# A change to a kernel

A Trainium2 kernel in raw Bass. Each change is traced through the code before it is run; then its result is given, and at the end why.

## The inputs

From the reference program:

~~~python
kernel_name = 'mk_xattn_ffn_d2_seqx_r4_4503e3'
~~~

The reference program's inputs, by name, type and shape:

~~~text
x: float32 [2, 512, 512]
ctx_2048: float32 [2, 1024, 512]
L0_ffn_gate_w: float32 [8, 512]
L0_ffn_w1: float32 [8, 512, 1024]
L0_ffn_w2: float32 [8, 1024, 512]
L0_ffn_w3: float32 [8, 512, 1024]
L1_xattn_Wq: float32 [512, 512]
L1_xattn_bq: float32 [512]
L1_xattn_Wkv: float32 [512, 1024]
L1_xattn_bkv: float32 [1024]
L1_xattn_Wp: float32 [512, 512]
L1_xattn_bp: float32 [512]
L1_ffn_w_gate: float32 [2048, 512]
L1_ffn_w_up: float32 [2048, 512]
L1_ffn_w_down: float32 [512, 2048]
L1_ffn_ln_weight: float32 [2048]
~~~

## The kernel

This version passes the check below. Parts that the changes do not touch are left out, as marked.

~~~python
from contextlib import ExitStack
import concourse.bass as bass
from concourse import mybir
F32 = mybir.dt.float32
BF16 = mybir.dt.bfloat16
F16 = mybir.dt.float16
I16 = mybir.dt.int16
I32 = mybir.dt.int32
U8 = mybir.dt.uint8
ALU = mybir.AluOpType
ACT = mybir.ActivationFunctionType
X = mybir.AxisListType.X
BYTES = {F32: 4, I32: 4, BF16: 2, F16: 2, I16: 2, U8: 1}
P = 128
B, SQ, SK, D = 2, 512, 1024, 512
H, HD = 16, 32
T = B * SQ
NT = T // P
NC = B * SK // P
KC = D // P
E, EH = 8, 1024
EC = EH // P
SLOTS = 2 * T // P + E - 1
FI = 2048
FC = FI // P
UNITS = B * H
QT, KT = SQ // P, SK // P
# ... lines 28 to 31 left out
KBLK, QBLK = 4, 4
KROW = KBLK * HD
VROW = KROW + 2
QROW = QBLK * HD
K3 = 3 * HD
K2 = 2 * HD
MAGIC = 12582912.0
# ... lines 39 to 44 left out
LN_EPS, RMS_EPS = 1e-5, 1e-6
CONSTS = 13
LN_STEPS = 3 * NT + 6
# ... lines 48 to 52 left out
def at(u):
    return u + 1
def past(u, n):
    return not isinstance(u, int) or u >= n
def within(u, n):
    return not isinstance(u, int) or u < n
def sweep(eng, n, body):
    for u in range(2):
        body(u, u, 0, u == 0, u == n - 1)
    pairs = max((n - 3) // 2, 0)
    if pairs:
        with eng.Fori(1, pairs + 1) as i:
            body(2 * i, 0, i, False, False)
            body(2 * i + 1, 1, i, False, False)
    for u in range(2 + 2 * pairs, n):
        body(u, u % 2, u // 2, False, u == n - 1)
def sweep4(eng, n, body):
    for u in range(4):
        body(u, u, 0, u == 0, u == n - 1)
    with eng.Fori(1, n // 4 - 1) as i:
        for a in range(4):
            body(4 * i + a, a, i, False, False)
    for u in range(n - 4, n):
        body(u, u % 4, u // 4, False, u == n - 1)
# ... lines 77 to 84 left out
def program(nc, x, ctx_in, gate_w, w1, w2, w3, Wq, bq, Wkv, bkv, Wp, bp, w_gate, w_up, w_down, ln_w, out):
    with ExitStack() as stack:
        def sem(name):
            return stack.enter_context(nc.semaphore(name))
        ARENA = 207 * 1024
        arena = stack.enter_context(nc.sbuf_tensor("arena", [P, ARENA], U8))
        scores = stack.enter_context(nc.psum_tensor("scores", [P, 4 * 512], F32))
        bank4 = stack.enter_context(nc.psum_tensor("bank4", [P, 512], F32))
        bank5 = stack.enter_context(nc.psum_tensor("bank5", [P, 512], F32))
        bank6 = stack.enter_context(nc.psum_tensor("bank6", [P, 512], F32))
        bank7 = stack.enter_context(nc.psum_tensor("bank7", [P, 512], F32))
        class Region:
            def __init__(self, start, end=ARENA):
                self.at, self.end = start, end
            def take(self, dtype, *shape):
                n = BYTES[dtype]
                for s in shape:
                    n *= s
                view = arena[:, self.at:self.at + n].bitcast(dtype)
                self.at += (n + 31) // 32 * 32
                assert self.at <= self.end, "the region is full"
                names = "abcdef"[:len(shape)]
                if len(shape) > 1:
                    sizes = {names[i]: shape[i] for i in range(len(shape))}
                    view = view.rearrange(f"p ({' '.join(names)}) -> p {' '.join(names)}", **sizes)
                return view
        kst_d = nc.dram_tensor("kst_d", (H, K3, B * SK), BF16, kind="Internal").ap()
        qst_d = nc.dram_tensor("qst_d", (H, K3, T), BF16, kind="Internal").ap()
        xs_d = nc.dram_tensor("xs_d", (SLOTS * P, D), F32, kind="Internal").ap()
        tern_d = nc.dram_tensor("tern_d", (3, P, FI * D // P), BF16, kind="Internal").ap()
        v_d = nc.dram_tensor("v_d", (NC, P, D), F32, kind="Internal").ap()
# ... lines 116 to 121 stand in the diff
        idb = keep.take(BF16, P)
        mask_q = keep.take(BF16, P)
        mask_k = keep.take(BF16, P)
        tri = keep.take(BF16, P)
        ones = keep.take(BF16, P)
        iota_e = keep.take(F32, E)
        iota_s = keep.take(F32, SLOTS + 1)
        stats = keep.take(F32, NT, 6)
        mv = keep.take(F32, NT, 2)
        std0 = keep.take(F32, NT)
        ln_t = keep.take(F32, 6, NT)
        wsums = keep.take(F32, NC, 3)
# ... lines 134 to 168 stand in the diff
        kA = [ra.take(BF16, KT, P) for _ in range(4)]
        kC = [ra.take(BF16, KT, P) for _ in range(4)]
        qA = [ra.take(BF16, QT, P) for _ in range(4)]
# ... lines 172 to 179 stand in the diff
        mparts = ra.take(BF16, QT, 2)
        osum = ra.take(F32, QT, HD)
        rl = ra.take(F32, QT)
        rm = Region(base)
        wbuf = [(rm.take(F32, 2, KC, EH), rm.take(F32, EC, D)) for _ in range(2)]
# ... lines 185 to 257 left out
        def context_parts(u):
            rows = kvrow.rearrange("p b h t c -> p b h (t c)")
            view = rows[:, bass.ds(u // KT, 1), :, bass.ds((u % KT) * KROW, KBLK * HD)]
            return view.rearrange("p b h (c d) -> p (b h) c d", d=HD)
# ... lines 262 to 267 left out
        w_rows = [w_gate, w_up, w_down.rearrange("o (c n) -> (o c) n", n=D)]
        def by_head(row):
            return row.rearrange("p (h d) -> p h d", h=H)
        def each(col, shape):
            return col.rearrange("p (n o) -> p n o", o=1).broadcast_to([P] + shape)
        x_t = x.rearrange("b (t p) d -> p (b t) d", p=P)
# ... lines 274 to 281 stand in the diff
        smax_done, max_done, m_step = sem("smax_done"), sem("max_done"), sem("m_step")
        st_done, exp_done, p1_done, p2_done = (sem(n) for n in ("st_done", "exp_done", "p1_done", "p2_done"))
        pv_done, oread_done, o_done = (sem(n) for n in ("pv_done", "oread_done", "o_done"))
        att_added = sem("att_added")
        gw_loaded, xs_zeroed = sem("gw_loaded"), sem("xs_zeroed")
# ... lines 287 to 308 left out
        p_ready = sem("p_ready")
        pT_in = [sem(f"pT_in{i}") for i in range(PBUF)]
# ... lines 311 to 317 stand in the diff
        lnw_loaded = sem("lnw_loaded")
        wT_in, wdT_in, bp_added = (sem(n) for n in ("wT_in", "wdT_in", "bp_added"))
# ... lines 320 to 324 left out
        stored = sem("stored")
# ... lines 326 to 361 stand in the diff
                sp.dma_start_transpose(qA[a], qrow[:, b, h].rearrange("p t c -> p (t c)")).then_inc(kq_in[a], 16)
            def stage_copies(u):
                a, k = u % 4, u // 4
                b, h = divmod(u, H)
                sp.wait_ge(kq_in[a], 32 * (k + 1))
                sp.dma_start(kC[a][0:K2], kA[a][0:K2]).then_inc(kq_copied[a], 16)
                sp.dma_start(qC[a][0:K2], qA[a][HD:HD + K2]).then_inc(kq_copied[a], 16)
# ... lines 369 to 372 left out
            for u in range(UNITS):
# ... lines 374 to 379 stand in the diff
            with sp.register("expert") as expert:
                def load_slot(u, a, k, first, last):
                    sp.reg_load(expert, slot_e[0:1, bass.ds(u, 1)])
                    e = sp.snap(expert)
                    if past(u, 2):
                        sp.wait_ge(xs_turned, at(u - 2))
                    if not first:
                        sp.dma_start(xsin[a], xs_d[bass.ds(u * P, P), :]).then_inc(xs_loaded[a], 16)
# ... lines 388 to 434 left out
        def _(pool):
# ... lines 436 to 452 left out
            made(pool.iota(iota_e, pattern=[[1, E]], base=0, channel_multiplier=0, allow_small_or_imprecise_dtypes=True))
# ... lines 454 to 482 stand in the diff
                    pool.wait_ge(v_made, 3 * (g - 1))
                pool.dma_start(vchunk[a], v_d[tiles].rearrange("t p d -> p t d")).then_inc(v_back, 16)
                pool.wait_ge(v_back, 16 * (g + 1))
                pool.tensor_tensor(vchunk[a], vchunk[a], vinv.rearrange("p (o d) -> p o d", o=1).broadcast_to([P, 4, D]), ALU.mult).then_inc(v_made, 1)
                pool.wait_ge(v_made, 3 * g + 1)
                pool.tensor_scalar(vchunk[a], vchunk[a], MAGIC, None, ALU.add).then_inc(v_made, 1)
                pool.wait_ge(v_made, 3 * g + 2)
                pool.tensor_scalar(vint[:, tiles], vchunk[a], MAGIC, None, ALU.subtract).then_inc(v_made, 1)
            pool.wait_ge(scattered, 16 * 2 * NT)
            pool.wait_ge(w_mean, 3)
# ... lines 493 to 544 left out
            for h in range(H):
                bias_head(h)
                if h == 0:
                    pool.wait_ge(wp_loaded, 32)
                    pool.wait_ge(ln_step, 3 * LN_STEPS)
                if h < NT:
                    pool.tensor_tensor(xres[:, h], xres[:, h], bp_row, ALU.add).then_inc(bp_added, 1)
# ... lines 552 to 554 left out
                pool.tensor_tensor(hball[:, t], hball[:, t], lnw, ALU.mult).then_inc(fy_done, 1)
# ... lines 556 to 601 stand in the diff
                    pe.wait_ge(kq_in[b], 32 * (k + 1))
                if past(u, 1) or t >= 2:
                    pe.wait_ge(max_done, QT * u + t - 1)
# ... lines 605 to 609 left out
                pe.matmul(scores[:, s + 512 + n - P:s + 512 + n], idb, mask_q, start=False, stop=True).then_inc(smax_done, 1)
            def turn_m(u, b):
                pe.wait_ge(m_step, 2 * u + 2)
                view = bank6[:].bitcast(BF16)
# ... lines 614 to 616 left out
            def st(u, a, k, first, r):
                if k == 0:
                    pe.wait_ge(kq_copied[a], 32 * (r + 1))
# ... lines 620 to 627 stand in the diff
                qa, qc = qA[a].rearrange("p t n -> p (t n)"), qC[a].rearrange("p t n -> p (t n)")
                pe.matmul(bank[:, 0:w], kA[a][:, k], qa[:, SQ - w:SQ], start=True, stop=False)
                ins = pe.matmul(bank[:, 0:w], kC[a][0:K2 + 2, k], qc[0:K2 + 2, SQ - w:SQ], start=False, stop=not diag)
# ... lines 631 to 743 left out
            def turn_q(u, a, first):
# ... lines 745 to 747 left out
                for g, bank in enumerate((bank4, bank5)):
                    view = bank[:].bitcast(BF16)
# ... lines 750 to 774 left out
            def a1_pv(h, a, t, first):
                i = t % PBUF
                bank = (bank6, bank7)[a]
# ... lines 778 to 806 left out
            def turn_o(t):
# ... lines 808 to 811 left out
                bank = (bank4, bank5)[t % 2]
# ... lines 813 to 829 left out
            def turn_x4(t):
# ... lines 831 to 837 left out
                view = x4_bank(t)[:].bitcast(BF16)
# ... lines 839 to 856 left out
            def turn_hidden(t):
# ... lines 858 to 860 left out
                for g in range(2):
                    if t:
                        pe.wait_ge(fhT_ready, 2 * (t - 1) + g + 1)
                    view = scores[:, 1024 + g * 512:1536 + g * 512].bitcast(BF16)
# ... lines 865 to 878 left out
            for t in range(NT):
                pe.wait_ge(fhT_ready, 2 * t + 2)
                bank = (bank6, bank7)[t % 2]
# ... lines 882 to 891 left out
        def _(act):
            act.dma_start(wkv, Wkv.rearrange("(k p) n -> p k n", p=P)).then_inc(wkv_loaded, 16)
            act.dma_start(bkv_row, bkv.partition_broadcast(P)).then_inc(wkv_loaded, 16)
            def copy_ctx(u, a):
# ... lines 896 to 951 stand in the diff
            def att_unit(u, a, k, first, last):
                b = (a + 1) % 4
                for g in range(4):
                    for j in (2 * g, 2 * g + 1):
# ... lines 956 to 958 left out
                        act.activation(eP[:, OFF[j]:OFF[j] + WID[j]], (bank4, bank5)[j % 2][:, 0:WID[j]], ACT.Exp, scale=SCALE).then_inc(exp_done, 1)
                    if not first:
                        act.wait_ge(pv_done, 4 * (u - 1) + g + 1)
                    if g == 3 and not last:
                        copy_m(u + 1, b)
# ... lines 964 to 970 stand in the diff
                for t in range(NT):
                    act.wait_ge(turned, at(t))
                    act.activation(dst[:, :, t * P:(t + 1) * P], banks[t % 2][:].rearrange("p (c n) -> p c n", c=KC), ACT.Copy).then_inc(ready, 1)
            std(2)
            copy_rows(XT, xn_turned, xT_ready, (bank4, bank5))
            act.wait_ge(r_step, 2)
            act.activation(r8[1], r8[0], ACT.Exp).then_inc(r_exp, 1)
# ... lines 978 to 1022 left out
            def half(g):
# ... lines 1024 to 1043 left out
            for t in range(NT):
                for q in range(4):
# ... lines 1046 to 1053 left out
                    act.activation(sgb[:, q * 512:(q + 1) * 512], scores[:, (q % 2) * 512:(q % 2) * 512 + 512], ACT.Silu, scale=gscale[:, 0, t:t + 1]).then_inc(fsilu_done, 1)
# ... lines 1055 to 1061 left out
            root(7, std0[:, half(1)], fsm[:, 0, half(1)])
            for t in range(len(HIDDEN_TURNS), NT):
# ... lines 1064 to 1123 stand in the diff
                            lambda: dve.tensor_tensor(tmp[:, 2], var, tmp[:, 1], ALU.mult),
                            lambda: dve.tensor_tensor(tmp[:, 3], tmp[:, 2], std, ALU.add),
                            lambda: dve.reciprocal(tmp[:, 4], tmp[:, 3]),
                            lambda: dve.tensor_scalar(tmp[:, 1], tmp[:, 4], 2.0, None, ALU.mult)):
                    ins().then_inc(step, 1)
                    n += 1
                    dve.wait_ge(step, n)
                return n
            def tile_stats(j, t):
                dve.bn_stats(stats[:, t], xres[:, t]).then_inc(ln_step, 1)
                dve.wait_ge(ln_step, LN_STEPS * j + 2 * t + 1)
                dve.bn_aggr(mv[:, t], stats[:, t]).then_inc(ln_step, 1)
            def layer_norm(j, dst):
                n = LN_STEPS * j + 2 * NT
                dve.wait_ge(ln_step, n)
                dve.tensor_scalar(ln_t[:, 0], mv[:, :, 1], LN_EPS, None, ALU.add).then_inc(ln_var, 1)
                dve.wait_ge(ln_var, j + 1)
                n = rsqrt(ln_t[:, 0], std0, ln_t, (ln_std, j + 1), ln_step, n)
                dve.scalar_tensor_tensor(ln_t[:, 5], mv[:, :, 0], -1.0, ln_t[:, 1], ALU.mult, ALU.mult).then_inc(ln_step, 1)
                n += 1
                dve.wait_ge(ln_step, n)
# ... lines 1145 to 1178 stand in the diff
                if t == 0 and past(u, 1):
                    dve.wait_ge(m_step, 2 * u)
                dve.reduce_max(mx[:, t:t + 1], scores[:, s:s + 512 + (t + 1) * P], X).then_inc(max_done, 1)
            def split_m(u, first):
                dve.wait_ge(max_done, QT * u + QT)
# ... lines 1184 to 1226 left out
            for t in range(NT):
                dve.tensor_tensor(by_head(xres[:, t]), by_head(xres[:, t]), oatt[:, t // QT, :, t % QT], ALU.add).then_inc(att_added, 1)
                dve.wait_ge(att_added, at(t))
                tile_stats(1, t)
# ... lines 1231 to 1236 stand in the diff
                ins.then_inc(r_step, 1)
                n += 1
# ... lines 1239 to 1276 left out
            r(dve.tensor_tensor(cmp, te[2].rearrange("p (o e) -> p o e", o=1).broadcast_to([P, SLOTS + 1, E]),
                                each(iota_s, [SLOTS + 1, E]), ALU.is_le))
            r(dve.tensor_reduce(slot_f, cmp, X, ALU.add))
            r(dve.tensor_scalar(slot_e, slot_f, float(E - 1), None, ALU.min))
# ... lines 1281 to 1287 stand in the diff
                dve.tensor_copy(xsT[a].rearrange("p c n -> p (c n)"), bank6[:, :]).then_inc(xsT_ready, 1)
            def slot(u, a, k, first, last):
                for half in range(2):
                    if not first:
                        dve.wait_ge(h_turned, 2 * (u - 1) + half + 1)
                    dve.wait_ge(silu_done, 2 * u + half + 1)
                    dve.wait_ge(up_done, 4 * u + 2 * half + 2)
                    dve.tensor_tensor(hb[:, half * 512:half * 512 + 512], scores[:, 1024 + half * 512:1536 + half * 512],
                                      sg[:, half * 512:half * 512 + 512], ALU.mult).then_inc(h_done, 1)
# ... lines 1297 to 1334 left out
            def read_scores(h, a, t, first):
# ... lines 1336 to 1338 left out
                for half in range(2):
                    s = half * 1024
                    dve.wait_ge(s_done, 2 * n + half + 1)
                    dve.tensor_scalar(ssb[i][:, s:s + 1024], scores[:, s:s + 1024], nsq[:, bass.ds(h, 1), t], None, ALU.mult, ALU.min,
                                      accum_out=nmx[i][:, half:half + 1]).then_inc(s_read, 1)
            def finish_head(h, a):
                bank = (bank6, bank7)[a]
# ... lines 1346 to 1379 left out
            def half(g):
# ... lines 1381 to 1502 left out
~~~

## The check

Each version is built for the chip and then run in the instruction-level simulator with its race detector on. The run must end, and the outputs must be finite and agree with the reference within bounds. A version can fail by a data race, a semaphore race, a deadlock, NaN or inf, wrong values, a read of memory that it has not written, or a refusal by the build. The simulator fills memory that was never written with NaN and refuses most reads of bytes that still belong to an earlier tile. The race detector takes semaphore waits and drains, with what follows from them, as order. Queue order serves between TensorE's matmuls and transposes, except in the row-tile case below; on another engine it does not order a compute instruction's write after an earlier compute instruction's read, whatever the distance. It also counts as data races, when nothing orders them, two engines on one PSUM bank and 32-partition quadrant, reads included; two matmuls from different row tiles of one tiling mode into one bank and quadrant; and two Pool instructions in which different Q7 cores both read or both write the same 16 partitions, the cores being counted from each operand's start partition. A wait on an engine's compute instruction covers its earlier compute instructions. Most reads of SBUF or PSUM bytes last written under another tensor's name are refused, padding included.

## Change 1, to the kernel above

~~~diff
--- before.py
+++ after.py
@@ -116,6 +116,7 @@
         ys_d = nc.dram_tensor("ys_d", (SLOTS * P, D), F32, kind="Internal").ap()
         keep = Region(0)
         xres = keep.take(F32, NT, D)
+        vint_at = keep.at
         vint = keep.take(BF16, NC, D)
         svrow = keep.take(F32, D)
         idf = keep.take(F32, P)
@@ -134,35 +135,40 @@
         wst = keep.take(F32, 5, 3)
         base = keep.at
         consts_made = sem("consts_made")
-        x_loaded = [sem(f"x_loaded{b}") for b in range(B)]
+        x_loaded = [sem(f"x_loaded{j}") for j in range(2)]
         wkv_loaded = sem("wkv_loaded")
-        ctx_loaded = [sem(f"ctx_loaded{a}") for a in range(2)]
+        ctx_loaded = [sem(f"ctx_loaded{a}") for a in range(4)]
         ctx_turned, ctxT_ready = sem("ctx_turned"), sem("ctxT_ready")
         c1_done, cr_done, c2_done, c3_done = (sem(n) for n in ("c1_done", "cr_done", "c2_done", "c3_done"))
         k_proj, v_proj, kf_done, vf_done = (sem(n) for n in ("k_proj", "v_proj", "kf_done", "vf_done"))
         k_step, kd_done = sem("k_step"), sem("kd_done")
         kq_done, kqr_done, krow_ready = (sem(n) for n in ("kq_done", "kqr_done", "krow_ready"))
-        k_turned, kT_ready = sem("k_turned"), sem("kT_ready")
+        kT_in = [sem(f"kT_in{a}") for a in range(2)]
         kst_stored = [sem(f"kst_stored{a}") for a in range(2)]
         ones_set = sem("ones_set")
-        v_step, all_reduced, v_stored, v_back, v_made = (
-            sem(n) for n in ("v_step", "all_reduced", "v_stored", "v_back", "v_made"))
+        v_step, all_reduced, v_back, v_made = (sem(n) for n in ("v_step", "all_reduced", "v_back", "v_made"))
+        v_stored = [sem(f"v_stored{a}") for a in range(2)]
+        vam_step = sem("vam_step")
         rk = Region(base)
         kvrow = rk.take(BF16, B, H, KT, KROW)
         after_kvrow = rk.at
         wkv = rk.take(F32, KC, 2 * D)
+        krow = [rk.take(BF16, H, 3, HD) for _ in range(2)]
+        kTbuf = [rk.take(BF16, 3 * HD * H // P, P) for _ in range(2)]
         bkv_row = rk.take(F32, 2 * D)
-        cin = [rk.take(F32, D) for _ in range(2)]
+        cin = [rk.take(F32, D) for _ in range(4)]
         cT = [rk.take(F32, KC, P) for _ in range(2)]
         cr = rk.take(F32, D)
         kf, kx, kr, kd, kqr = (rk.take(F32, H, HD) for _ in range(5))
         kam, ks, kinv = (rk.take(F32, H) for _ in range(3))
-        krow = [rk.take(BF16, H, 3, HD) for _ in range(2)]
-        kTbuf = [rk.take(BF16, H, P) for _ in range(2)]
-        vf = rk.take(F32, NC, D)
         wpiece = [rk.take(F32, 3, D) for _ in range(2)]
-        zero = rk.take(F32, D)
-        vam = kf.rearrange("p a b -> p (a b)")
+        after_kv = rk.at
+        spare = Region(vint_at)
+        zero = spare.take(F32, D)
+        vam = spare.take(F32, D)
+        qr_late = spare.take(F32, QT, D)
+        vabs = spare.take(F32, D)
+        assert spare.at <= vint_at + 2 * NC * D
         ra = Region(after_kvrow)
         qrow = ra.take(BF16, B, H, QT, QROW)
         vst = [ra.take(BF16, KT, VROW) for _ in range(2)]
@@ -172,8 +178,10 @@
         qC = [ra.take(BF16, QT, P) for _ in range(4)]
         oatt = ra.take(F32, B, H, QT, HD)
         xn0 = oatt.rearrange("p b h t d -> p (b h t d)").rearrange("p (t d) -> p t d", t=NT)
-        qr = Region(ra.at).take(F32, NT, D)
+        qr = Region(ra.at).take(F32, QT, D)
         eP = ra.take(F32, NP)
+        assert ra.at >= after_kv
+        vf = Region(ra.at).take(F32, 2, D)
         p1 = ra.take(F16, NP)
         p2 = ra.take(F16, NP)
         mx = ra.take(F32, QT)
@@ -274,8 +282,7 @@
         out_t = out.rearrange("b (t p) d -> p (b t) d", p=P)
         ctx_t = ctx_in.rearrange("b (t p) d -> (b t) p d", p=P)
         ln_step, ln_var, ln_std = sem("ln_step"), sem("ln_var"), sem("ln_std")
-        qs12, qs_r, qs3 = (sem(n) for n in ("qs12", "qs_r", "qs3"))
-        qrow_ready = sem("qrow_ready")
+        qs_step = sem("qs_step")
         v_in = [sem(f"v_in{a}") for a in range(2)]
         kq_in, kq_copied = ([sem(f"{n}{a}") for a in range(4)] for n in ("kq_in", "kq_copied"))
         m_turned, m_ready = sem("m_turned"), sem("m_ready")
@@ -311,7 +318,7 @@
         av_done, a_post = sem("av_done"), sem("a_post")
         o_turned, oT_ready, o_proj, o_added = (sem(n) for n in ("o_turned", "oT_ready", "o_proj", "o_added"))
         wpiece_loaded = [sem(f"wpiece_loaded{a}") for a in range(2)]
-        wpiece_done, wsum_done, w_mean = (sem(n) for n in ("wpiece_done", "wsum_done", "w_mean"))
+        wpiece_done, w_mean = (sem(n) for n in ("wpiece_done", "w_mean"))
         w_in = [sem(f"w_in{a}") for a in range(2)]
         w_step, tern_made = sem("w_step"), sem("tern_made")
         tern_stored = [sem(f"tern_stored{a}") for a in range(2)]
@@ -326,36 +333,52 @@
         block = stack.enter_context(nc.Block())
         @block.sync
         def _(sp):
+            k_rows = kst_d.rearrange("h r n -> (h r) n").rearrange("(m p) n -> p m n", p=P)
+            def load_ctx(u):
+                if u >= 4:
+                    sp.wait_ge(ctx_turned, u - 3)
+                    sp.wait_ge(c1_done, u - 3)
+                    sp.wait_ge(cr_done, u - 3)
+                sp.dma_start(cin[u % 4], ctx_t[u]).then_inc(ctx_loaded[u % 4], 16)
+            def load_pieces(u):
+                if u >= 2:
+                    sp.wait_ge(wpiece_done, u - 1)
+                for w in range(3):
+                    sp.dma_start(wpiece[u % 2][:, w], w_rows[w][u * P:(u + 1) * P, :]).then_inc(wpiece_loaded[u % 2], 16)
+            def load_x(t):
+                if t >= 2:
+                    sp.wait_ge(ln_step, 2 * (t - 1))
+                sp.dma_start(xres[:, t], x_t[:, t]).then_inc(x_loaded[t % 2], 16)
             def store_v(u):
-                sp.wait_ge(vf_done, at(u))
-                sp.dma_start(v_d[bass.ds(u, 1)].rearrange("t p d -> p (t d)"), vf[:, bass.ds(u, 1)].rearrange("p u d -> p (u d)")).then_inc(v_stored, 16)
-            def load_ctx(u, a, k, first, last):
-                if past(u, 2):
-                    sp.wait_ge(ctx_turned, at(u - 2))
-                    sp.wait_ge(c1_done, at(u - 2))
-                    sp.wait_ge(cr_done, at(u - 2))
-                sp.dma_start(cin[a], ctx_t[bass.ds(u, 1)].rearrange("a p d -> p (a d)")).then_inc(ctx_loaded[a], 16)
-                if past(u, 2):
-                    sp.wait_ge(wpiece_done, at(u - 2))
-                for w in range(3):
-                    sp.dma_start(wpiece[a][:, w], w_rows[w][bass.ds(u * P, P), :]).then_inc(wpiece_loaded[a], 16)
-                if past(u, 2):
+                sp.wait_ge(vf_done, u + 1)
+                sp.dma_start(v_d[u], vf[:, u % 2]).then_inc(v_stored[u % 2], 16)
+            def turn_k(u):
+                sp.wait_ge(krow_ready, u + 1)
+                if u >= 2:
+                    sp.wait_ge(kst_stored[u % 2], 16 * (u // 2))
+                sp.dma_start_transpose(kTbuf[u % 2], krow[u % 2].rearrange("p h c d -> p (h c d)")).then_inc(kT_in[u % 2], 16)
+            for u in range(2):
+                load_ctx(u)
+            for u in range(NC):
+                if u + 2 < NC:
+                    load_ctx(u + 2)
+                if u % 2 == 0:
+                    load_x(u // 2)
+                load_pieces(u)
+                if u >= 2:
                     store_v(u - 2)
-            sweep(sp, NC, load_ctx)
-            for b in range(B):
-                sp.dma_start(xres[:, b * QT:(b + 1) * QT, :], x_t[:, b * QT:(b + 1) * QT, :]).then_inc(x_loaded[b], 16)
+                    turn_k(u - 2)
             for u in (NC - 2, NC - 1):
                 store_v(u)
+                turn_k(u)
             sp.wait_ge(consts_made, CONSTS + 1)
-            for s in range(SLOTS):
-                sp.dma_start(xs_d[s * P:(s + 1) * P, :], zero).then_inc(xs_zeroed, 16)
-            sp.wait_ge(qrow_ready, 1)
-            for a in range(2):
-                sp.wait_ge(kst_stored[a], 16 * (NC // 2))
-            sp.wait_ge(ones_set, 6)
             def stage_turned(u):
                 a, k = u % 4, u // 4
                 b, h = divmod(u, H)
+                if b == 0:
+                    sp.wait_ge(qs_step, 4 + 2 * (h // (H // 2)))
+                else:
+                    sp.wait_ge(ones_set, 11)
                 if u >= 4:
                     sp.wait_ge(st_done, KT * (u - 3))
                 sp.dma_start_transpose(kA[a], kvrow[:, b, h].rearrange("p t c -> p (t c)")).then_inc(kq_in[a], 16)
@@ -374,6 +397,10 @@
                 if u + 1 < UNITS:
                     stage_turned(u + 1)
                 stage_copies(u)
+                if 2 <= u < 2 + SLOTS:
+                    sp.dma_start(xs_d[(u - 2) * P:(u - 1) * P, :], zero).then_inc(xs_zeroed, 16)
+            for a in range(2):
+                sp.wait_ge(kst_stored[a], 16 * (NC // 2))
             sp.wait_ge(att_added, NT)
             sp.dma_start(gw[0:E, :], gate_w).then_inc(gw_loaded, 16)
             sp.wait_ge(r_step, R_STEPS)
@@ -454,29 +481,44 @@
             made(pool.iota(iota_s, pattern=[[1, SLOTS + 1]], base=0, channel_multiplier=0, allow_small_or_imprecise_dtypes=True))
             assert n == CONSTS
             pool.memset(zero, 0.0).then_inc(consts_made, 1)
-            def store_k(u, a, k, first, last):
-                pool.wait_ge(kT_ready, 2 * u + 2)
-                pool.dma_start(kst_d[:, :, bass.ds(u * P, P)].rearrange("h r n -> r h n"), kTbuf[a][0:K3]).then_inc(kst_stored[a], 16)
-            sweep(pool, NC, store_k)
-            pool.wait_ge(v_step, 1)
-            pool.partition_all_reduce(svrow, vam, P, bass.bass_isa.ReduceOp.absmax).then_inc(all_reduced, 1)
-            pool.wait_ge(all_reduced, 1)
-            pool.wait_ge(wsum_done, 1)
-            pool.partition_all_reduce(wst[:, 1], wst[:, 0], P, bass.bass_isa.ReduceOp.add).then_inc(all_reduced, 1)
-            pool.wait_ge(all_reduced, 2)
-            pool.wait_ge(qrow_ready, 1)
+            k_rows = kst_d.rearrange("h r n -> (h r) n").rearrange("(m p) n -> p m n", p=P)
+            for u in range(NC):
+                pool.wait_ge(kT_in[u % 2], 16 * (u // 2 + 1))
+                pool.dma_start(k_rows[:, :, u * P:(u + 1) * P], kTbuf[u % 2]).then_inc(kst_stored[u % 2], 16)
+            pool.wait_ge(consts_made, CONSTS + 1)
+            pool.wait_ge(ln_step, LN_STEPS)
             for a in range(4):
                 pool.memset(kC[a][K2:K2 + 2].rearrange("p t n -> p (t n)"), 1.0).then_inc(ones_set, 1)
                 pool.wait_ge(ones_set, a + 1)
             for a in range(2):
                 pool.memset(vst[a][:, :, KROW:VROW], 1.0).then_inc(ones_set, 1)
+                pool.wait_ge(ones_set, 5 + a)
+            for a in range(2):
+                pool.wait_ge(kst_stored[a], 16 * (NC // 2))
+            rows = xn0[:, QT:NT].rearrange("p t (h d) -> p t h d", h=H)
+            rest = qr_late.rearrange("p t (h d) -> p t h d", h=H)
+            parts = qrow[:, 1].rearrange("p h t (c d) -> p t h c d", d=HD)
+            pool.tensor_copy(parts[:, :, :, 1], rows).then_inc(ones_set, 1)
+            pool.wait_ge(ones_set, 7)
+            pool.tensor_copy(parts[:, :, :, 3], rows).then_inc(ones_set, 1)
+            pool.tensor_tensor(rest, rows, parts[:, :, :, 1], ALU.subtract).then_inc(ones_set, 1)
+            pool.wait_ge(ones_set, 9)
+            pool.tensor_copy(parts[:, :, :, 2], rest).then_inc(ones_set, 1)
+            pool.wait_ge(ones_set, 10)
+            pool.tensor_tensor(parts[:, :, :, 0], rest, parts[:, :, :, 2], ALU.subtract).then_inc(ones_set, 1)
+            pool.wait_ge(vam_step, NC + 1)
+            pool.partition_all_reduce(svrow, vam, P, bass.bass_isa.ReduceOp.absmax).then_inc(all_reduced, 1)
+            pool.wait_ge(all_reduced, 1)
+            pool.wait_ge(qs_step, 7)
+            pool.partition_all_reduce(wst[:, 1], wst[:, 0], P, bass.bass_isa.ReduceOp.add).then_inc(all_reduced, 1)
+            pool.wait_ge(all_reduced, 2)
             pool.wait_ge(r_step, R_STEPS)
             pool.wait_ge(xs_zeroed, 16 * SLOTS)
             for t in range(NT):
                 for j in range(2):
                     pool.indirect_dma_start(xs_d, bass.IndirectOffsetOnAxis(ap=posi[:, j, t:t + 1], axis=0), xn[:, t, :], None).then_inc(scattered, 16)
             pool.wait_ge(scattered, 16 * 2 * NT)
-            pool.wait_ge(v_step, 3)
+            pool.wait_ge(v_step, 2)
             for g in range(NC // 4):
                 a, tiles = g % 2, slice(4 * g, 4 * g + 4)
                 if g >= 2:
@@ -556,46 +598,33 @@
         @block.tensor
         def _(pe):
             pe.wait_ge(consts_made, CONSTS)
-            def turn_k(u, a):
-                pe.wait_ge(krow_ready, at(u))
-                if past(u, 1):
-                    pe.wait_ge(kT_ready, 2 * u)
-                for g, bank in enumerate((bank4, bank5)):
-                    view = bank[:].bitcast(BF16)
-                    for h in range(8):
-                        ins = pe.transpose(view[0:K3, h * P:(h + 1) * P],
-                                           krow[a][:, 8 * g + h].rearrange("p c d -> p (c d)"), idb)
-                    ins.then_inc(k_turned, 1)
             def turn_ctx(u, a, k):
                 pe.wait_ge(ctx_loaded[a], 16 * (k + 1))
-                if past(u, 1):
-                    pe.wait_ge(ctxT_ready, at(u - 1))
+                if past(u, 2):
+                    pe.wait_ge(ctxT_ready, at(u - 2))
                 for c in range(KC):
-                    ins = pe.transpose(bank6[:, c * P:(c + 1) * P], cin[a][:, c * P:(c + 1) * P], idf)
+                    ins = pe.transpose((bank6, bank4)[a % 2][:, c * P:(c + 1) * P], cin[a][:, c * P:(c + 1) * P], idf)
                 ins.then_inc(ctx_turned, 1)
             def kv_tile(u, a, k, first, last):
                 if first:
                     turn_ctx(0, 0, 0)
                 if not last:
-                    turn_ctx(u + 1, 1 - a, k + a)
+                    turn_ctx(u + 1, (a + 1) % 4, k + (a + 1) // 4)
                 pe.wait_ge(ctxT_ready, at(u))
                 if first:
                     pe.wait_ge(wkv_loaded, 32)
-                else:
-                    pe.wait_ge(kf_done, at(u - 1))
+                if past(u, 2):
+                    pe.wait_ge(kf_done, at(u - 2))
+                s = 1024 * (a % 2)
                 for c in range(KC):
-                    ins = pe.matmul(scores[:, 0:D], cT[a][:, c], wkv[:, c, 0:D], start=c == 0, stop=c == KC - 1)
+                    ins = pe.matmul(scores[:, s:s + D], cT[a % 2][:, c], wkv[:, c, 0:D], start=c == 0, stop=c == KC - 1)
                 ins.then_inc(k_proj, 1)
-                if not first:
-                    pe.wait_ge(vf_done, at(u - 1))
+                if past(u, 2):
+                    pe.wait_ge(vf_done, at(u - 2))
                 for c in range(KC):
-                    ins = pe.matmul(scores[:, D:2 * D], cT[a][:, c], wkv[:, c, D:2 * D], start=c == 0, stop=c == KC - 1)
+                    ins = pe.matmul(scores[:, s + D:s + 2 * D], cT[a % 2][:, c], wkv[:, c, D:2 * D], start=c == 0, stop=c == KC - 1)
                 ins.then_inc(v_proj, 1)
-                if not first:
-                    turn_k(u - 1, 1 - a)
-                if last:
-                    turn_k(u, a)
-            sweep(pe, NC, kv_tile)
+            sweep4(pe, NC, kv_tile)
             def smax(u, b, t, k):
                 s = 1024 * (t % 2)
                 if t == 0:
@@ -620,8 +649,8 @@
                     pe.wait_ge(m_ready, at(u))
                 if not (first and k < 2):
                     pe.wait_ge(exp_done, KT * u + k - 1)
-                else:
-                    pe.wait_ge(kT_ready, 2 * NC)
+                elif k == 0:
+                    pe.wait_ge(ones_set, 6)
                 bank = (bank4, bank5)[k % 2]
                 w = WID[k]
                 diag = k >= HALF
@@ -896,56 +925,66 @@
                 if past(u, 2):
                     act.wait_ge(v_proj, at(u - 2))
                 act.wait_ge(ctx_turned, at(u))
-                act.activation(cT[a].rearrange("p c n -> p (c n)"), bank6[:, :], ACT.Copy).then_inc(ctxT_ready, 1)
-            def first_part(u, a):
+                act.activation(cT[a % 2].rearrange("p c n -> p (c n)"), (bank6, bank4)[a % 2][:, :], ACT.Copy).then_inc(ctxT_ready, 1)
+            def first_part(u, a, j):
+                if past(u, 2):
+                    act.wait_ge(kT_in[a % 2], 16 * j)
                 act.wait_ge(kd_done, at(u))
-                act.activation(krow[a][:, :, 0], kd, ACT.Copy).then_inc(kq_done, 1)
+                act.activation(krow[a % 2][:, :, 0], kd, ACT.Copy).then_inc(kq_done, 1)
             def second_part(u, a):
                 act.wait_ge(kqr_done, at(u))
-                act.activation(krow[a][:, :, 1], kqr, ACT.Copy).then_inc(kq_done, 1)
+                act.activation(krow[a % 2][:, :, 1], kqr, ACT.Copy).then_inc(kq_done, 1)
+            def abs_v(u):
+                act.wait_ge(vf_done, u + 1)
+                act.wait_ge(vam_step, u + 1)
+                act.activation(vabs, vf[:, u % 2], ACT.Abs).then_inc(c2_done, 1)
             def kv_tile(u, a, k, first, last):
                 if first:
                     copy_ctx(0, 0)
                 if not last:
-                    copy_ctx(u + 1, 1 - a)
+                    copy_ctx(u + 1, (a + 1) % 4)
                 if not first:
-                    first_part(u - 1, 1 - a)
+                    first_part(u - 1, (a - 1) % 4, 2 * k + (a - 1) // 2)
                 act.wait_ge(ctx_loaded[a], 16 * (k + 1))
                 parts = context_parts(u)
                 act.activation(parts[:, :, 0:3:2], cin[a].rearrange("p (h o d) -> p h o d", h=H, o=1).broadcast_to([P, H, 2, HD]),
                                ACT.Copy).then_inc(c1_done, 1)
                 if not first:
-                    second_part(u - 1, 1 - a)
+                    second_part(u - 1, (a - 1) % 4)
                 act.wait_ge(cr_done, at(u))
                 act.activation(parts[:, :, 1], by_head(cr), ACT.Copy).then_inc(c2_done, 1)
+                if last:
+                    std(1)
                 if not first:
-                    copy_kT(u - 1, 1 - a, k - 1 + a)
+                    abs_v(u - 1)
+                act.wait_ge(wpiece_loaded[a % 2], 48 * (2 * k + a // 2 + 1))
+                for w in range(3):
+                    ins = act.activation(wpiece[a % 2][:, w], wpiece[a % 2][:, w], ACT.Abs, accum_out=wsums[:, u, w:w + 1])
+                ins.then_inc(wpiece_done, 1)
                 if last:
-                    first_part(u, a)
+                    first_part(u, a, 2 * k + a // 2)
                     second_part(u, a)
-                    copy_kT(u, a, k)
-            def copy_kT(u, a, k):
-                if past(u, 2):
-                    act.wait_ge(kst_stored[a], 16 * k)
-                for g, bank in enumerate((bank4, bank5)):
-                    act.wait_ge(k_turned, 2 * u + g + 1)
-                    act.activation(kTbuf[a][0:K3, 8 * g:8 * g + 8].rearrange("p h n -> p (h n)"),
-                                   bank[:].bitcast(BF16)[0:K3, :], ACT.Copy).then_inc(kT_ready, 1)
-            act.preload_act_table(ACT.Copy)
-            sweep(act, NC, kv_tile)
+                    abs_v(u)
             def std(n):
                 act.wait_ge(ln_var, n)
                 act.activation(std0, ln_t[:, 0], ACT.Sqrt).then_inc(ln_std, 1)
-            std(1)
-            act.wait_ge(all_reduced, 1)
-            for b in range(B):
-                act.wait_ge(ln_step, LN_STEPS - NT + (b + 1) * QT)
-                rows = xn0[:, b * QT:(b + 1) * QT].rearrange("p t (h d) -> p t h d", h=H)
-                parts = qrow[:, b].rearrange("p h t (c d) -> p t h c d", d=HD)
-                for blk in (1, 3):
-                    act.activation(parts[:, :, :, blk], rows, ACT.Copy).then_inc(qs12, 1)
-                act.wait_ge(qs_r, b + 1)
-                act.activation(parts[:, :, :, 2], qr[:, b * QT:(b + 1) * QT].rearrange("p t (h d) -> p t h d", h=H), ACT.Copy).then_inc(qs12, 1)
+            act.preload_act_table(ACT.Copy)
+            for u in range(NC):
+                kv_tile(u, u % 4, u // 4, u == 0, u == NC - 1)
+            act.preload_act_table(ACT.Exp)
+            rows = xn0[:, 0:QT].rearrange("p t (h d) -> p t h d", h=H)
+            parts = qrow[:, 0].rearrange("p h t (c d) -> p t h c d", d=HD)
+            rest = qr.rearrange("p t (h d) -> p t h d", h=H)
+            act.wait_ge(ln_step, LN_STEPS - NT + QT)
+            for g in range(2):
+                hs = slice(g * H // 2, (g + 1) * H // 2)
+                act.activation(parts[:, :, hs, 1], rows[:, :, hs], ACT.Copy).then_inc(kq_done, 1)
+            for g in range(2):
+                hs = slice(g * H // 2, (g + 1) * H // 2)
+                act.wait_ge(qs_step, g + 1)
+                act.activation(parts[:, :, hs, 2], rest[:, :, hs], ACT.Copy).then_inc(kq_done, 1)
+            for a in range(2):
+                act.wait_ge(v_stored[a], 16 * (NC // 2))
             def copy_m(u, b):
                 act.wait_ge(m_turned, at(u))
                 act.activation(qC[b][K2:K2 + 2].rearrange("p t n -> p (t n)"), bank6[:].bitcast(BF16)[K2:K2 + 2, 0:SQ], ACT.Copy).then_inc(m_ready, 1)
@@ -964,7 +1003,6 @@
                     act.wait_ge(exp_done, KT * u + 2 * g + 2)
                     s, e = OFF[2 * g], OFF[2 * g + 1] + WID[2 * g + 1]
                     act.activation(p1[:, s:e], eP[:, s:e], ACT.Copy).then_inc(p1_done, 1)
-            act.preload_act_table(ACT.Exp)
             copy_m(0, 0)
             sweep4(act, UNITS, att_unit)
             def copy_rows(dst, turned, ready, banks):
@@ -1064,60 +1102,6 @@
                 copy_hidden(t)
         @block.vector
         def _(dve):
-            def less_first_part(u, a):
-                dve.wait_ge(kq_done, 2 * u + 1)
-                dve.wait_ge(kd_done, at(u))
-                dve.tensor_tensor(kqr, kd, krow[a][:, :, 0], ALU.subtract).then_inc(kqr_done, 1)
-            def third_part(u, a):
-                dve.wait_ge(kq_done, 2 * u + 2)
-                dve.wait_ge(kqr_done, at(u))
-                dve.tensor_tensor(krow[a][:, :, 2], kqr, krow[a][:, :, 1], ALU.subtract).then_inc(krow_ready, 1)
-            def kv_tile(u, a, k, first, last):
-                parts = context_parts(u)
-                if not first:
-                    less_first_part(u - 1, 1 - a)
-                dve.wait_ge(c1_done, at(u))
-                if not first:
-                    dve.wait_ge(c3_done, at(u - 1))
-                dve.tensor_tensor(by_head(cr), by_head(cin[a]), parts[:, :, 0], ALU.subtract).then_inc(cr_done, 1)
-                dve.wait_ge(k_proj, at(u))
-                if first:
-                    dve.wait_ge(wkv_loaded, 32)
-                dve.tensor_tensor(kf.rearrange("p h d -> p (h d)"), scores[:, 0:D], bkv_row[:, 0:D], ALU.add).then_inc(kf_done, 1)
-                if not first:
-                    third_part(u - 1, 1 - a)
-                dve.wait_ge(kf_done, at(u))
-                dve.tensor_reduce(kam, kf, X, ALU.max, apply_absolute_value=True).then_inc(k_step, 1)
-                dve.wait_ge(k_step, 5 * u + 1)
-                dve.tensor_scalar(ks, kam, 1.0 / 127.0, 1e-8, ALU.mult, ALU.max).then_inc(k_step, 1)
-                dve.wait_ge(k_step, 5 * u + 2)
-                dve.reciprocal(kinv, ks).then_inc(k_step, 1)
-                dve.wait_ge(k_step, 5 * u + 3)
-                dve.tensor_tensor(kx, kf, each(kinv, [H, HD]), ALU.mult).then_inc(k_step, 1)
-                dve.wait_ge(k_step, 5 * u + 4)
-                dve.tensor_scalar(kr, kx, MAGIC, MAGIC, ALU.add, ALU.subtract).then_inc(k_step, 1)
-                dve.wait_ge(k_step, 5 * u + 5)
-                dve.tensor_tensor(kd, kr, each(ks, [H, HD]), ALU.mult).then_inc(kd_done, 1)
-                dve.wait_ge(v_proj, at(u))
-                dve.tensor_tensor(vf[:, bass.ds(u, 1)].rearrange("p u d -> p (u d)"), scores[:, D:2 * D], bkv_row[:, D:2 * D], ALU.add).then_inc(vf_done, 1)
-                dve.wait_ge(c2_done, at(u))
-                dve.tensor_tensor(parts[:, :, 3], by_head(cr), parts[:, :, 1], ALU.subtract).then_inc(c3_done, 1)
-                dve.wait_ge(wpiece_loaded[a], 48 * (k + 1))
-                dve.tensor_reduce(wsums[:, bass.ds(u, 1)].rearrange("p u w -> p (u w)"), wpiece[a], X, ALU.add,
-                                  apply_absolute_value=True).then_inc(wpiece_done, 1)
-                if last:
-                    less_first_part(u, a)
-                    third_part(u, a)
-            sweep(dve, NC, kv_tile)
-            dve.wait_ge(wpiece_done, NC)
-            dve.tensor_reduce(wst[:, 0], wsums.rearrange("p u w -> p w u"), X, ALU.add).then_inc(wsum_done, 1)
-            dve.wait_ge(vf_done, NC)
-            dve.tensor_reduce(vam, vf.rearrange("p t d -> p d t"), X, ALU.max, apply_absolute_value=True).then_inc(v_step, 1)
-            dve.wait_ge(all_reduced, 2)
-            dve.tensor_scalar(wst[:, 2], wst[:, 1], 1.0 / (FI * D), 1e-5, ALU.mult, ALU.max).then_inc(w_mean, 1)
-            dve.wait_ge(w_mean, 1)
-            for j, half in ((3, 0.5), (4, -0.5)):
-                dve.tensor_scalar(wst[:, j], wst[:, 2], half, None, ALU.mult).then_inc(w_mean, 1)
             def rsqrt(var, std, tmp, ready, step, n):
                 dve.wait_ge(ready[0], ready[1])
                 for ins in (lambda: dve.reciprocal(tmp[:, 1], std),
@@ -1145,34 +1129,92 @@
                 for t in range(NT):
                     dve.tensor_scalar(dst[:, t], xres[:, t], ln_t[:, 1, t:t + 1], ln_t[:, 5, t:t + 1], ALU.mult, ALU.add).then_inc(ln_step, 1)
                 assert n + NT == LN_STEPS * (j + 1)
-            for b in range(B):
-                dve.wait_ge(x_loaded[b], 16)
-            for a in range(2):
-                dve.wait_ge(kst_stored[a], 16 * (NC // 2))
-            dve.wait_ge(v_step, 1)
-            dve.wait_ge(v_stored, 16 * NC)
-            dve.wait_ge(krow_ready, NC)
+            def less_first_part(u, a):
+                dve.wait_ge(kq_done, 2 * u + 1)
+                dve.wait_ge(kd_done, at(u))
+                dve.tensor_tensor(kqr, kd, krow[a % 2][:, :, 0], ALU.subtract).then_inc(kqr_done, 1)
+            def third_part(u, a):
+                dve.wait_ge(kq_done, 2 * u + 2)
+                dve.wait_ge(kqr_done, at(u))
+                dve.tensor_tensor(krow[a % 2][:, :, 2], kqr, krow[a % 2][:, :, 1], ALU.subtract).then_inc(krow_ready, 1)
+            def kv_tile(u, a, k, first, last):
+                parts = context_parts(u)
+                if not first:
+                    less_first_part(u - 1, (a - 1) % 4)
+                if a % 2:
+                    t = 2 * k + a // 2
+                    dve.wait_ge(x_loaded[a // 2], 16 * (k + 1))
+                    tile_stats(0, t)
+                if last:
+                    dve.wait_ge(ln_step, 2 * NT)
+                    dve.tensor_scalar(ln_t[:, 0], mv[:, :, 1], LN_EPS, None, ALU.add).then_inc(ln_var, 1)
+                dve.wait_ge(c1_done, at(u))
+                if not first:
+                    dve.wait_ge(c3_done, at(u - 1))
+                dve.tensor_tensor(by_head(cr), by_head(cin[a]), parts[:, :, 0], ALU.subtract).then_inc(cr_done, 1)
+                s = 1024 * (a % 2)
+                dve.wait_ge(k_proj, at(u))
+                if first:
+                    dve.wait_ge(wkv_loaded, 32)
+                dve.tensor_tensor(kf.rearrange("p h d -> p (h d)"), scores[:, s:s + D], bkv_row[:, 0:D], ALU.add).then_inc(kf_done, 1)
+                if not first:
+                    third_part(u - 1, (a - 1) % 4)
+                dve.wait_ge(kf_done, at(u))
+                dve.tensor_reduce(kam, kf, X, ALU.max, apply_absolute_value=True).then_inc(k_step, 1)
+                dve.wait_ge(k_step, 5 * u + 1)
+                dve.tensor_scalar(ks, kam, 1.0 / 127.0, 1e-8, ALU.mult, ALU.max).then_inc(k_step, 1)
+                dve.wait_ge(k_step, 5 * u + 2)
+                dve.reciprocal(kinv, ks).then_inc(k_step, 1)
+                dve.wait_ge(k_step, 5 * u + 3)
+                dve.tensor_tensor(kx, kf, each(kinv, [H, HD]), ALU.mult).then_inc(k_step, 1)
+                dve.wait_ge(k_step, 5 * u + 4)
+                dve.tensor_scalar(kr, kx, MAGIC, MAGIC, ALU.add, ALU.subtract).then_inc(k_step, 1)
+                dve.wait_ge(k_step, 5 * u + 5)
+                dve.tensor_tensor(kd, kr, each(ks, [H, HD]), ALU.mult).then_inc(kd_done, 1)
+                dve.wait_ge(v_proj, at(u))
+                if past(u, 2):
+                    dve.wait_ge(v_stored[a % 2], 16 * (2 * k + a // 2))
+                dve.tensor_tensor(vf[:, a % 2], scores[:, s + D:s + 2 * D], bkv_row[:, D:2 * D], ALU.add).then_inc(vf_done, 1)
+                dve.wait_ge(c2_done, max(1, 2 * u))
+                dve.tensor_tensor(parts[:, :, 3], by_head(cr), parts[:, :, 1], ALU.subtract).then_inc(c3_done, 1)
+                if not first:
+                    widen(u - 1)
+            def widen(u):
+                dve.wait_ge(c2_done, 2 * u + 3 if u < NC - 1 else 2 * NC)
+                dve.wait_ge(vam_step, u + 1)
+                dve.tensor_tensor(vam, vabs, vam, ALU.max).then_inc(vam_step, 1)
+            dve.memset(vam, 0.0).then_inc(vam_step, 1)
+            for u in range(NC):
+                kv_tile(u, u % 4, u // 4, u == 0, u == NC - 1)
+            n = rsqrt(ln_t[:, 0], std0, ln_t, (ln_std, 1), ln_step, 2 * NT)
+            dve.scalar_tensor_tensor(ln_t[:, 5], mv[:, :, 0], -1.0, ln_t[:, 1], ALU.mult, ALU.mult).then_inc(ln_step, 1)
+            less_first_part(NC - 1, (NC - 1) % 4)
+            dve.wait_ge(wpiece_done, NC)
+            dve.wait_ge(ln_step, n + 1)
             for t in range(NT):
-                tile_stats(0, t)
-            layer_norm(0, xn0)
-            for b in range(B):
-                s = slice(b * QT, (b + 1) * QT)
-                rows = xn0[:, s].rearrange("p t (h d) -> p t h d", h=H)
-                rest = qr[:, s].rearrange("p t (h d) -> p t h d", h=H)
-                parts = qrow[:, b].rearrange("p h t (c d) -> p t h c d", d=HD)
-                dve.wait_ge(qs12, 3 * b + 1)
-                dve.wait_ge(ln_step, LN_STEPS)
-                dve.tensor_tensor(rest, rows, parts[:, :, :, 1], ALU.subtract).then_inc(qs_r, 1)
-                dve.wait_ge(qs12, 3 * b + 3)
-                dve.wait_ge(qs_r, b + 1)
-                dve.tensor_tensor(parts[:, :, :, 0], rest, parts[:, :, :, 2], ALU.subtract).then_inc(qs3, 1)
-            dve.wait_ge(qs3, B)
-            dve.wait_ge(qs12, 3 * B)
+                if t == QT:
+                    third_part(NC - 1, (NC - 1) % 4)
+                dve.tensor_scalar(xn0[:, t], xres[:, t], ln_t[:, 1, t:t + 1], ln_t[:, 5, t:t + 1], ALU.mult, ALU.add).then_inc(ln_step, 1)
+            assert n + 1 + NT == LN_STEPS
+            rows = xn0[:, 0:QT].rearrange("p t (h d) -> p t h d", h=H)
+            parts = qrow[:, 0].rearrange("p h t (c d) -> p t h c d", d=HD)
+            rest = qr.rearrange("p t (h d) -> p t h d", h=H)
+            dve.wait_ge(ln_step, LN_STEPS)
+            for g in range(2):
+                hs = slice(g * H // 2, (g + 1) * H // 2)
+                dve.wait_ge(kq_done, 2 * NC + g + 1)
+                dve.tensor_tensor(rest[:, :, hs], rows[:, :, hs], parts[:, :, hs, 1], ALU.subtract).then_inc(qs_step, 1)
+            for g in range(2):
+                hs = slice(g * H // 2, (g + 1) * H // 2)
+                dve.tensor_copy(parts[:, :, hs, 3], parts[:, :, hs, 1]).then_inc(qs_step, 1)
+                dve.wait_ge(kq_done, 2 * NC + 3 + g)
+                dve.wait_ge(qs_step, g + 1)
+                dve.tensor_tensor(parts[:, :, hs, 0], rest[:, :, hs], parts[:, :, hs, 2], ALU.subtract).then_inc(qs_step, 1)
+            widen(NC - 1)
+            dve.tensor_reduce(wst[:, 0], wsums.rearrange("p u w -> p w u"), X, ALU.add).then_inc(qs_step, 1)
             dve.wait_ge(c3_done, NC)
-            dve.wait_ge(c2_done, NC)
+            dve.wait_ge(c2_done, 2 * NC)
             dve.wait_ge(c1_done, NC)
-            dve.wait_ge(xs_zeroed, 16 * SLOTS)
-            dve.memset(rl, 1.0).then_inc(qrow_ready, 1)
             def take_max(u, t):
                 s = 1024 * (t % 2)
                 dve.wait_ge(smax_done, QT * u + t + 1)
@@ -1231,6 +1273,11 @@
             layer_norm(1, xn)
             dve.wait_ge(gw_turned, 1)
             dve.tensor_copy(gwT.rearrange("p c e -> p (c e)"), bank6[:, 0:KC * E]).then_inc(gwT_ready, 1)
+            dve.wait_ge(all_reduced, 2)
+            dve.tensor_scalar(wst[:, 2], wst[:, 1], 1.0 / (FI * D), 1e-5, ALU.mult, ALU.max).then_inc(w_mean, 1)
+            dve.wait_ge(w_mean, 1)
+            for j, half in ((3, 0.5), (4, -0.5)):
+                dve.tensor_scalar(wst[:, j], wst[:, 2], half, None, ALU.mult).then_inc(w_mean, 1)
             n = 0
             def r(ins):
                 nonlocal n
@@ -1281,7 +1328,7 @@
             assert n == R_STEPS
             dve.wait_ge(all_reduced, 1)
             dve.tensor_scalar(svrow, svrow, 1.0 / 127.0, 1e-8, ALU.mult, ALU.max).then_inc(v_step, 1)
-            dve.wait_ge(v_step, 2)
+            dve.wait_ge(v_step, 1)
             dve.reciprocal(vinv, svrow).then_inc(v_step, 1)
             def copy_slot(u, a):
                 dve.wait_ge(xs_turned, at(u))
~~~

### Trace

1. Hunks in order.
- Allocation: `vint_at`; `zero`, `vam`, `qr_late` and `vabs` move into vint's bytes; `cin` ×4; `krow` and `kTbuf` (now 12 blocks) follow `wkv`; `qr` is halved; `vf` becomes two slots after eP.
- Semaphores: per-slot `v_stored`, `kT_in`, `vam_step`, `qs_step`.
- SP: unrolled `load_ctx`, `load_pieces`, `load_x`, `store_v`, `turn_k`; the zero DMAs go into the unit loop.
- Pool: K stores, memsets, the b=1 half of qrow, two all-reduces.
- PE: K transposes removed; ctx transposes alternate bank6/bank4; projections alternate score banks 0,1 and 2,3; `sweep4`.
- ACT: abs sums of wpiece, elementwise abs of vf, `std(1)` early, the b=0 qrow copies.
- DVE: LN statistics inside the tiles, running `widen`, b=0 parts, w_mean moved later.

2. Layout in bytes from after_kvrow. rk: wkv 0–16384, krow 2×3072 to 22528, kTbuf 2×3072 to 28672, bkv_row to 32768, cin to 40960, cT to 45056, cr to 47104, five 2048 tiles to 57344, smalls to 57536, wpiece to 69824. ra: qrow 0–32768, vst 2×2080 to 36928, kA to 45120, kC to 53312, qA to 57408, qC to 61504, oatt/xn0 to 77888, then qr (8192) sharing eP. vf starts after eP, beyond 69824, and shares p1. So qrow[:,0] covers exactly wkv, and qrow[:,1] covers krow, kTbuf and bkv_row. In vint: 2048+2048+8192+2048 = 14336, at most 16384.

3. K transposition. krow flattens to h*96+c*32+d, 1536 columns in 12 blocks. `k_rows` merges (h r) and splits it as (m p), the same index. Buffer reuse: ACT's `first_part(u-1)` waits for `kT_in` 16*j. At u=2 (a=2), j=0 and `past(1,2)` is false. At u=4 (a=0,k=1), j=2-1=1, the transpose of tile 1, for tile 3. The last call has j=7 for tile 15, which covers tile 13. kTbuf reuse waits for `kst_stored` 16*(u//2). The Pool store waits for 16*(u//2+1). No two DMAs in flight share one of these semaphores.

4. Can SP's order deadlock? SP iteration u does load_ctx(u+2) (needs tile u-2), load_x (at t=u/2 it needs stats t-2, in tile u-3), load_pieces(u) (wpiece_done u-1, tile u-2), store_v(u-2), turn_k(u-2) (third_part in DVE tile u-1). DVE tile u-1 needs v_stored of u-3, issued in SP iteration u-1, and ctx u-1, loaded in iteration u-3. ACT tile u-1 needs pieces u-1, also issued, and turn_k(u-4), issued in iteration u-2. Every need points back. At the end, turn_k(13) is in iteration 15, ahead of ACT's first_part(15).

5. ctx ring. Load u≥4 waits for ctx_turned, c1_done and cr_done ≥ u-3, so tile u-4's PE, ACT and DVE reads are over. PE uses k+(a+1)//4: at u=3 that is slot 0, count 32. The bank waits for ctxT_ready u-1 (tile u-2), and cT waits for v_proj of u-2. Scores wait for kf_done and vf_done of u-2, the same banks. `sweep4` with n=16 gives 0–3, i=1,2, then 12–15.

6. c2_done carries two kinds of increment, all on ACT. Tile 0 gives 1. Tile u gives 2u from the copy and 2u+1 from `abs_v(u-1)`; tile 15 ends with 32. DVE waits max(1,2u), which matches; `widen(u)` waits 2u+3, and 32 for u=15. vam_step: memset 1, widen(u) makes u+2; abs_v(u) waits u+1, so vabs is not overwritten before widen(u-1) has read it. Pool's NC+1=17 is the last. vf slot reuse: v_stored 16*(u//2) for the DMA read, and widen(u-2) in tile u-1 for ACT's read.

7. Piece sums: the wait is 48*(u//2+1), all three DMAs. The three in-place Abs ops write separate wsums columns. DVE's `wait_ge(wpiece_done, NC)` comes before xn0 writes over wpiece and before the wsums reduction.

8. Layer norm. Statistics give 16 increments and rsqrt five, so n=21; one more is 22; eight rows make 30 = LN_STEPS. `std(1)` comes after ACT's cr_done wait for tile 15; DVE issues ln_var ahead of that cr_done, so no cycle. ACT's 30-8+4=26 is exactly xn0 rows 0–3. x_loaded[t%2] waits 16*(t//2+1); the reload waits for ln_step 2(t-1).

9. DVE same-engine reuse, where queue order does not protect a write after a read. kqr is read by third_part(u-1) and rewritten in less_first_part(u), which waits for kd_done(u), raised by a later DVE instruction, so the read is covered. kd is covered by kqr_done, cr by c3_done and by c2_done for ACT's read.

10. qrow b=0. ACT's writes over wkv follow ln_step 26, behind DVE's wait for v_proj 16, so PE has finished. kq_done runs 33,34 then 35,36; DVE waits for the same values. qs_step: 1,2; 3,4; 5,6; 7. SP waits 4 for heads 0–7 and 6 for 8–15. At 4, block 3 and block 0 of heads 0–7 are written and blocks 1 and 2 are known through kq_done. All kvrow writes precede: c3 of tile 15 is older on DVE, and it waited for c2_done 30.

11. Does unit 0 overwrite qr while heads 8–15 are still being computed, since SP starts at 4? exp writes eP only after st, which needs m_ready, from split_m behind max_done; take_max is after qs_step 6 and 7 on DVE. This chain covers DVE's reads and, through kq_done 36, ACT's. p1 over vf is likewise behind widen(15) (c2_done 32) and ACT's v_stored waits of 128.

12. Pool. The memset of kC partitions 64–65 lands on cr, kf and the edge of kd; `pool.wait_ge(ln_step, LN_STEPS)` puts it after third_part(15) and all tile reads. Each memset is waited for before the next, so the core shift from start partition 64 to 0 is closed. qrow[:,1] is written after both kst_stored at 128. The copies run 7, 8, 9, 10, 11, with waits at 7, 9 and 10 before dependent reads. Operands are SBUF only, legal for GpSimd, which per the Trainium skill's GPSIMD reference cannot reach PSUM. xn0[:,4:8] is oatt's b=1 half; units 16 and up are staged only after ones_set 11, so b=0 outputs touch other bytes.

13. Removed waits. kT_ready before st becomes ones_set 6; bank5 has no earlier user, and bank4's ACT reads precede kq_done 36. The DVE wait for xs_zeroed protected old `zero` bytes; now Pool waits 16*23 before scattering and before vint. SP's u from 2 to 24 gives 23 zero DMAs within 32 units. qr_late is overwritten by vint after all_reduced, which covers older Pool work. v_d reads by Pool follow r_step, which follows ACT's v_stored waits.

14. w_mean waits for all_reduced 2, which needs qs_step 7 and vam_step 17 among others but not r_step, so no cycle with r_step. Lines writing vst data and other users of w_mean are left out; nothing printed conflicts.

15. Nothing found fails. The riskiest new access is exp's write of eP over qr while the second half of the heads is pending; it is closed by `dve.wait_ge(kq_done, 2 * NC + 3 + g)` ahead of take_max's max_done. The forecast is that the version passes.

Verdict before the run: it passes the check (chance of passing: 84 in 100).

### Result

The version passed the check. It also gave the right result on a Trainium2 chip.

## Why change 1 passed

A near version failed with a data race:

~~~text
RaceCondition: Serialization hazard (Pool instruction with Q7 core 4 writing SBUF partitions 64-79 then Pool instruction with Q7 core 0 writing SBUF partitions 64-79): the earlier instruction is Pool instruction #19 and engine Pool is only synchronized with Pool instructions through #18 when the current instruction issues; two Q7 cores both reading, or both writing, the same 16 SBUF partitions at the same time can corrupt data and hang the Pool engine (seen on trn2 hardware). Make the Pool engine wait for the earlier instruction's completion before it issues the current one.
Earlier instruction:
[cut]
~~~

From that version to this one:

~~~diff
--- before.py
+++ after.py
@@ -486,4 +486,5 @@
                 pool.wait_ge(kT_in[u % 2], 16 * (u // 2 + 1))
                 pool.dma_start(k_rows[:, :, u * P:(u + 1) * P], kTbuf[u % 2]).then_inc(kst_stored[u % 2], 16)
+            pool.wait_ge(consts_made, CONSTS + 1)
             pool.wait_ge(ln_step, LN_STEPS)
             for a in range(4):
@@ -518,5 +519,5 @@
                     pool.indirect_dma_start(xs_d, bass.IndirectOffsetOnAxis(ap=posi[:, j, t:t + 1], axis=0), xn[:, t, :], None).then_inc(scattered, 16)
             pool.wait_ge(scattered, 16 * 2 * NT)
-            pool.wait_ge(v_step, 3)
+            pool.wait_ge(v_step, 2)
             for g in range(NC // 4):
                 a, tiles = g % 2, slice(4 * g, 4 * g + 4)
@@ -1328,5 +1329,5 @@
             dve.wait_ge(all_reduced, 1)
             dve.tensor_scalar(svrow, svrow, 1.0 / 127.0, 1e-8, ALU.mult, ALU.max).then_inc(v_step, 1)
-            dve.wait_ge(v_step, 2)
+            dve.wait_ge(v_step, 1)
             dve.reciprocal(vinv, svrow).then_inc(v_step, 1)
             def copy_slot(u, a):
~~~

The riskiest spot is on Pool, where `pool.memset(zero, 0.0).then_inc(consts_made, 1)` is followed by memsets of `kC[a][K2:K2 + 2]`. `zero` starts at partition 0, so core 4 writes partitions 64-79. `kC` starts at K2 = 64, so core 0 serves that same group.

By the message and the check, two Q7 cores writing the same 16 partitions is a race even when the bytes differ, and Pool order does not prevent it. The Trainium skill's GPSIMD page likewise says consecutive Pool instructions are no barrier between cores.

`pool.wait_ge(consts_made, CONSTS + 1)` closes the gap, because it needs the fourteenth increment, which is `zero`'s. The near version lacked that line. It still had `ln_step`, but that chain runs through PE's `pe.wait_ge(consts_made, CONSTS)`, which excludes `zero`. This fits "only synchronized with Pool instructions through #18". The cut message names no operands, but the only differing line ahead of the `kC` memsets waits for `zero`'s increment, so #19 is the `zero` memset and the later one the first `kC` memset.

The `v_step` lines mend a separate fault. With the old count, `dve.wait_ge(v_step, 2)` follows a single increment and could never be met. The message does not report that fault.

In the kernel before the change, `kC`'s memsets stood behind `pool.wait_ge(all_reduced, 2)`, a wait on later Pool instructions that covered `zero`. Moving them ahead of the reductions removed that cover.

The trace in hindsight. The forecast was right, but without the deciding reason. Step 12 saw the Pool core shift and closed only "from start partition 64 to 0". It never tested the shift from `zero` (start 0) to `kC` (start 64), and `pool.wait_ge(consts_made, CONSTS + 1)` is cited nowhere.

Step 12 is also false in "lands on cr, kf and the edge of kd". By step 2's layout `kC` spans 45120–53312, so it also covers kx (49152–51200) and kr (51200–53248). The `ln_step` wait covers these too.

Step 14 rested on left-out lines for `vst` data and other users of `w_mean`; the pass settles that doubt for the checker.

To carry over. When a change moves a Pool instruction whose operand starts at a nonzero partition ahead of earlier waits, find the last unwaited Pool instruction before it with another start partition. Then check that some wait that Pool has passed before the moved instruction, its own or through a chain of other engines' waits, counts that instruction's own increment or, if it is compute, a later Pool compute instruction's, not only the one before it, or that an explicit drain on Pool stands between.
